# Shorter PSUM lifetimes for the routing and tile-planning steps of a grouped mixture-of-experts macaron kernel

A Trainium2 kernel in Tile, reviewed for correctness before it was run.

## The reference

~~~python
import numpy as np
import jax
import jax.numpy as jnp
def _softmax(x, axis=-1):
    return jax.nn.softmax(x, axis=axis)
def _gelu(x):
    return jax.nn.gelu(x, approximate=True)
def _silu(x):
    return jax.nn.silu(x)
def _sigmoid(x):
    return jax.nn.sigmoid(x)
def _layernorm(x, axis=-1, eps=1e-05):
    m = jnp.mean(x, axis=axis, keepdims=True)
    v = jnp.var(x, axis=axis, keepdims=True)
    return (x - m) / jnp.sqrt(v + eps)
def _scatter_add(tgt, idx, src, axis=0):
    return tgt.at[idx].add(src)
def _segment_sum(src, seg, n):
    return jax.ops.segment_sum(src, seg, n)
kernel_name = 'mk_macaron_d1_jaxref_r8_ae60fc'
def setup_inputs(seed: int=0):
    np.random.seed(seed)
    _w = jnp.asarray
    def _L0_attn_setup():
        import jax, jax.numpy as jnp
        import numpy as np
        DIM = 128
        DIM_HEAD = 16
        HEADS = 8
        EPS = 1e-05
        def rms_norm(x, gamma):
            n = jnp.sqrt(jnp.sum(x * x, axis=-1, keepdims=True))
            return gamma * (x / jnp.maximum(n, 1e-12)) * x.shape[-1] ** 0.5
        def second_taylor_expansion(x):
            d = x.shape[-1]
            x0 = jnp.ones(x.shape[:-1] + (1,), dtype=x.dtype)
            x2 = jnp.einsum('...i,...j->...ij', x, x) * 0.5 ** 0.5
            x2 = x2.reshape(x.shape[:-1] + (d * d,))
            return jnp.concatenate([x0, x, x2], axis=-1)
        key = jax.random.key(seed)
        ks = jax.random.split(key, 4)
        b, n = (4, 1024)
        dim_inner = DIM_HEAD * HEADS
        x = jax.random.normal(ks[0], (b, n, DIM), dtype=jnp.float32)
        gamma = jnp.ones((DIM,), dtype=jnp.float32)
        w_q = jax.random.normal(ks[1], (DIM, dim_inner), dtype=jnp.float32) * DIM ** (-0.5)
        w_kv = jax.random.normal(ks[2], (DIM, dim_inner * 2), dtype=jnp.float32) * DIM ** (-0.5)
        w_out = jax.random.normal(ks[3], (dim_inner, DIM), dtype=jnp.float32) * dim_inner ** (-0.5)
        return {'x': x, 'gamma': gamma, 'w_q': w_q, 'w_kv': w_kv, 'w_out': w_out}
    _L0_attn_in = _L0_attn_setup()
    def _L0_ffn_setup():
        import jax, jax.numpy as jnp
        import numpy as np
        D, H, O, E, TOPK = (128, 512, 128, 8, 2)
        B, L = (2, 256)
        ROUTE_SCALE = 1.0
        key = jax.random.key(seed)
        ks = jax.random.split(key, 7)
        gb = float(np.sqrt(6.0 / (E + D)))
        return {'x': jax.random.normal(ks[0], (B, L, D), dtype=jnp.float32), 'gate_w': jax.random.uniform(ks[1], (E, D), jnp.float32, -gb, gb), 'gate_b': jnp.zeros((E,), jnp.float32), 'w1': jax.random.normal(ks[2], (E, D, H), jnp.float32) * 0.02, 'b1': jnp.zeros((E, H), jnp.float32), 'w2': jax.random.normal(ks[3], (E, H, O), jnp.float32) * 0.02, 'b2': jnp.zeros((E, O), jnp.float32)}
    _L0_ffn_in = _L0_ffn_setup()
    _d = {'L0_attn_x': _L0_attn_in['x'], 'L0_attn_gamma': _L0_attn_in['gamma'], 'L0_attn_w_q': _L0_attn_in['w_q'], 'L0_attn_w_kv': _L0_attn_in['w_kv'], 'L0_attn_w_out': _L0_attn_in['w_out'], 'L0_ffn_gate_w': _L0_ffn_in['gate_w'], 'L0_ffn_gate_b': _L0_ffn_in['gate_b'], 'L0_ffn_w1': _L0_ffn_in['w1'], 'L0_ffn_b1': _L0_ffn_in['b1'], 'L0_ffn_w2': _L0_ffn_in['w2'], 'L0_ffn_b2': _L0_ffn_in['b2']}
    _x0 = _d['L0_attn_x']
    _d['L0_attn_x'] = jax.random.normal(jax.random.fold_in(jax.random.key(seed), 1), (8, 512, 128), dtype=_x0.dtype)
    del _x0
    return _d
def reference(L0_attn_x, L0_attn_gamma, L0_attn_w_q, L0_attn_w_kv, L0_attn_w_out, L0_ffn_gate_w, L0_ffn_gate_b, L0_ffn_w1, L0_ffn_b1, L0_ffn_w2, L0_ffn_b2):
    def _L0_attn_ref(x, gamma, w_q, w_kv, w_out):
        import jax, jax.numpy as jnp
        import numpy as np
        DIM = 128
        DIM_HEAD = 16
        HEADS = 8
        EPS = 1e-05
        def rms_norm(x, gamma):
            n = jnp.sqrt(jnp.sum(x * x, axis=-1, keepdims=True))
            return gamma * (x / jnp.maximum(n, 1e-12)) * x.shape[-1] ** 0.5
        def second_taylor_expansion(x):
            d = x.shape[-1]
            x0 = jnp.ones(x.shape[:-1] + (1,), dtype=x.dtype)
            x2 = jnp.einsum('...i,...j->...ij', x, x) * 0.5 ** 0.5
            x2 = x2.reshape(x.shape[:-1] + (d * d,))
            return jnp.concatenate([x0, x, x2], axis=-1)
        b, n, _ = x.shape
        h, dh = (HEADS, DIM_HEAD)
        normed = rms_norm(x, gamma)
        q = (normed @ w_q).reshape(b, n, h, dh).transpose(0, 2, 1, 3)
        kv = (normed @ w_kv).reshape(b, n, 2, h, dh).transpose(2, 0, 3, 1, 4)
        k, v = (kv[0], kv[1])
        q = q * dh ** (-0.5)
        q = second_taylor_expansion(q)
        k = second_taylor_expansion(k)
        kv_state = jnp.einsum('bhnd,bhne->bhde', k, v)
        k_sum = jnp.sum(k, axis=2)
        den = jnp.einsum('bhnd,bhd->bhn', q, k_sum)
        qk_inv = 1.0 / jnp.maximum(den, EPS)
        out = jnp.einsum('bhnd,bhde->bhne', q, kv_state) * qk_inv[..., None]
        out = out.transpose(0, 2, 1, 3).reshape(b, n, h * dh)
        return out @ w_out
    def _L0_ffn_ref(x, gate_w, gate_b, w1, b1, w2, b2):
        import jax, jax.numpy as jnp
        import numpy as np
        D, H, O, E, TOPK = (128, 512, 128, 8, 2)
        B, L = (2, 256)
        ROUTE_SCALE = 1.0
        Bb, Ll, Dd = x.shape
        N = Bb * Ll
        x_flat = x.reshape(N, Dd)
        logits = x_flat @ gate_w.T + gate_b
        probs = jax.nn.softmax(logits * ROUTE_SCALE, axis=-1)
        topk_vals, topk_idx = jax.lax.top_k(probs, TOPK)
        dense_gate = jnp.zeros((N, E), probs.dtype).at[jnp.arange(N)[:, None], topk_idx].set(topk_vals)
        h = jax.nn.relu(jnp.einsum('nd,edh->neh', x_flat, w1) + b1)
        y = jnp.einsum('neh,eho->neo', h, w2) + b2
        out_flat = jnp.einsum('ne,neo->no', dense_gate, y)
        return out_flat.reshape(Bb, Ll, O)
    x = L0_attn_x
    x = x + 0.5 * _L0_ffn_ref(_layernorm(x, axis=-1), L0_ffn_gate_w, L0_ffn_gate_b, L0_ffn_w1, L0_ffn_b1, L0_ffn_w2, L0_ffn_b2)
    x = x + _L0_attn_ref(_layernorm(x, axis=-1), L0_attn_gamma, L0_attn_w_q, L0_attn_w_kv, L0_attn_w_out)
    x = x + 0.5 * _L0_ffn_ref(_layernorm(x, axis=-1), L0_ffn_gate_w, L0_ffn_gate_b, L0_ffn_w1, L0_ffn_b1, L0_ffn_w2, L0_ffn_b2)
    return x
_drawn_inputs = setup_inputs
def setup_inputs(seed=0):
    import zlib
    import numpy as np
    out = dict(_drawn_inputs(seed))
    spreads = {'L0_attn_gamma': (1.0, 0.2),
     'L0_ffn_gate_b': (0.0, 0.8),
     'L0_ffn_b1': (0.0, 0.49),
     'L0_ffn_b2': (0.0, 0.1)}
    factors = {}
    for name, (base, spread) in spreads.items():
        noise = np.random.default_rng([zlib.crc32(name.encode()), seed]).standard_normal(out[name].shape)
        drawn = base * np.exp(spread * noise) if base else spread * noise
        out[name] = jnp.asarray(drawn.astype(out[name].dtype))
    for name, factor in factors.items():
        out[name] = (out[name] * factor).astype(out[name].dtype)
    return out
~~~

## The kernel before

This version deadlocked:

~~~text
DeadlockException: Deadlock detected!
Tile pt_t0_0_14_1846 (needed by I-1847, InstMatmult from kernel.py::414) is waiting for a slot of tag 'mis' of pool 'ps_mis' (bufs=2); all of that tag's slots are held by pc_t0_1_1811, px_t0_1_1820.
If the tiles on a line above must be live at the same time, raise bufs= for their tag or give some of them another tag.
  line 699, in kernel: with tile.TileContext(nc) as tc:
~~~

~~~python
from contextlib import ExitStack
from itertools import chain
import concourse.bass as bass
import concourse.tile as tile
from concourse import mybir
from concourse.masks import make_identity
from concourse._compat import with_exitstack
F32 = mybir.dt.float32
I32 = mybir.dt.int32
AF = mybir.ActivationFunctionType
ALU = mybir.AluOpType
AX = mybir.AxisListType
PSUM = bass.MemoryType.PSUM
P = 128
HEADS = 8
DH = 16
SLOT = 32
NS = 4
E = 8
LN_EPS = 1e-5
NORM_MIN = 1e-12
DEN_MIN = 1e-5
RSQRT_SEED = float(0x5F3759DF)
N = 256
GROUPS = 2
STEPS = 8
@with_exitstack
def macaron_kernel(ctx: ExitStack, tc: tile.TileContext, x, gamma, w_q, w_kv, w_out, gate_wT, gate_b, w1, b1T, w2, b2, out):
    nc = tc.nc
    B, S, D = x.shape
    H = w1.shape[2]
    T = S // P
    NC = H // P
    GB = B // GROUPS
    GT = GB * T
    NT = (2 * GB * S + E * (N - 1)) // N
    CAP = GB * S + N
    Q = E * NC + 1
    ROWS = E * CAP + N
    const = ctx.enter_context(tc.tile_pool(name="const", bufs=1))
    prep = ctx.enter_context(tc.tile_pool(name="prep", bufs=2))
    work = ctx.enter_context(tc.tile_pool(name="work", bufs=2))
    small = ctx.enter_context(tc.tile_pool(name="small", bufs=3))
    ps_big = ctx.enter_context(tc.tile_pool(name="ps_big", bufs=2, space=PSUM))
    ps_acc = ctx.enter_context(tc.tile_pool(name="ps_acc", bufs=2, space=PSUM))
    ps_mis = ctx.enter_context(tc.tile_pool(name="ps_mis", bufs=2, space=PSUM))
    def psum_misc(name):
        return ps_mis.tile([P, S], F32, tag="mis", name=name)
    def row(t, b):
        return t[b].rearrange("(p t) d -> p t d", t=T)
    x_all = const.tile([P, B * T, D], F32, name="x_all")
    xs = [x_all[:, bass.ts(b, T), :] for b in range(B)]
    gwT = const.tile([P, E], F32, name="gwT")
    gb = const.tile([P, 1, E], F32, name="gb")
    b1s = const.tile([P, E, NC], F32, name="b1s")
    b2rows = const.tile([Q, D], F32, name="b2rows")
    gam = const.tile([P, 1], F32, name="gam")
    wq_raw = const.tile([P, HEADS * DH], F32, name="wq_raw")
    wkv_raw = const.tile([P, 2 * HEADS * DH], F32, name="wkv_raw")
    wo = const.tile([P, D], F32, name="wo")
    nc.sync.dma_start(xs[0], row(x, 0))
    nc.scalar.dma_start(gwT, gate_wT)
    nc.scalar.dma_start(gb[:, 0, :], gate_b.partition_broadcast(P))
    nc.scalar.dma_start(b1s, b1T)
    nc.gpsimd.memset(b2rows, 0.0)
    nc.scalar.dma_start(b2rows[0 : E * NC : NC, :], b2)
    for b in range(1, B):
        nc.sync.dma_start(xs[b], row(x, b))
    nc.sync.dma_start(gam, gamma.rearrange("(d one) -> d one", one=1))
    nc.sync.dma_start(wq_raw, w_q)
    nc.sync.dma_start(wkv_raw, w_kv)
    nc.sync.dma_start(wo, w_out)
    ident = const.tile([P, P], F32, name="ident")
    make_identity(nc, ident)
    all_ones = const.tile([P, P], F32, name="all_ones")
    nc.gpsimd.memset(all_ones, 1.0)
    below = const.tile([P, P], F32, name="below")
    nc.gpsimd.affine_select(out=below, in_=all_ones, compare_op=ALU.is_gt, fill=0.0, base=0, pattern=[[1, P]], channel_multiplier=-1)
    region = const.tile([P, 1, E], F32, name="region")
    for e in range(E):
        nc.gpsimd.memset(region[:, :, e : e + 1], float(e * CAP))
    iota_n = const.tile([P, NT], F32, name="iota_n")
    iota_i = const.tile([P, NT], I32, name="iota_i")
    nc.gpsimd.iota(iota_i, pattern=[[1, NT]], base=0, channel_multiplier=0)
    nc.vector.tensor_copy(iota_n, iota_i)
    before = const.tile([Q, Q], F32, name="before")
    qi = const.tile([Q, 3], I32, name="qi")
    qf = const.tile([Q, 3], F32, name="qf")
    nc.gpsimd.iota(qi[:, 0:1], pattern=[[0, 1]], base=0, channel_multiplier=1)
    nc.vector.tensor_scalar(qi[:, 1:2], qi[:, 0:1], NC.bit_length() - 1, None, ALU.arith_shift_right)
    nc.vector.tensor_scalar(qi[:, 2:3], qi[:, 0:1], NC - 1, None, ALU.bitwise_and)
    nc.vector.tensor_copy(qf, qi)
    lead = const.tile([Q, 1], F32, name="lead")
    nc.vector.tensor_scalar(lead, qf[:, 2:3], 0.0, None, ALU.is_equal)
    qe = const.tile([Q, Q], I32, name="qe")
    nc.gpsimd.iota(qe, pattern=[[1, Q]], base=0, channel_multiplier=0)
    nc.vector.tensor_scalar(qe, qe, NC.bit_length() - 1, None, ALU.arith_shift_right)
    nc.vector.tensor_copy(before, qe)
    nc.vector.tensor_scalar(before, before, qf[:, 1:2], lead, ALU.is_gt, ALU.mult)
    chunk_of = const.tile([Q, NC, NT], F32, name="chunk_of")
    for c in range(NC):
        nc.vector.tensor_scalar(chunk_of[:, c, :], iota_n[0:Q], 0.0, float(c), ALU.mult, ALU.add)
    nc.vector.tensor_scalar(chunk_of, chunk_of, qf[:, 2:3], None, ALU.is_equal)
    last = const.tile([Q, 1], F32, name="last")
    nc.vector.tensor_scalar(last, qf[:, 1:2], float(E), None, ALU.is_equal)
    spare = const.tile([Q, 1], F32, name="spare")
    nc.vector.tensor_scalar(spare, last, 4.0 * NT, None, ALU.mult)
    which = const.tile([Q, 3], F32, name="which")
    nc.vector.tensor_scalar(which[:, 0:1], qf[:, 1:2], lead, None, ALU.mult)
    nc.vector.scalar_tensor_tensor(which[:, 0:1], last, -float(E), which[:, 0:1], ALU.mult, ALU.add)
    nc.vector.tensor_scalar(which[:, 1:2], qf[:, 1:2], float(CAP), None, ALU.mult)
    nc.vector.tensor_copy(which[:, 2:3], lead)
    steps = const.tile([1, 2 * NT], F32, name="steps")
    nc.vector.memset(steps, 0.0)
    nc.vector.tensor_scalar(steps[:, NT : 2 * NT], iota_n[0:1], float(N), None, ALU.mult)
    b1T32 = const.tile([Q, P], F32, name="b1T32")
    def last_on(engine):
        return next(i for i in reversed(nc.cur_bb.bb.instructions) if i.engine == engine)
    def apart(key, i):
        tc.declare_no_dep(i.ins, group=key, reason="rows of their own")
        tc.add_to_no_dep_group(key, i.ins)
    dram = ctx.enter_context(tc.tile_pool(name="dram", bufs=1, space=bass.MemoryType.DRAM))
    xg = [[dram.tile([ROWS, D], F32, name=f"xg{i}_{g}") for g in range(GROUPS)] for i in range(2)]
    yg = [[dram.tile([NT * N, D], F32, name=f"yg{i}_{g}") for g in range(GROUPS)] for i in range(2)]
    choices = [const.tile([P, 2, B * T, E], F32, name=f"choices{i}") for i in range(2)]
    at = [const.tile([P, 2, B * T], F32, name=f"at{i}") for i in range(2)]
    rows = [const.tile([P, 2, B * T], I32, name=f"rows{i}") for i in range(2)]
    yrows = [const.tile([P, 2, B * T], I32, name=f"yrows{i}") for i in range(2)]
    gates = [const.tile([P, 2, B * T], F32, name=f"gates{i}") for i in range(2)]
    runs = {}
    for n in (1, 2):
        runs[n] = const.tile([P, E * n * T], F32, name=f"runs{n}")
        nc.gpsimd.memset(runs[n], 1.0)
        nc.gpsimd.memset(runs[n][:, 0 : E * n * T : n * T], 0.0)
    counts = [[[const.tile([P, E], F32, name=f"counts{i}_{g}_{b}") for b in range(GB + 1)] for g in range(GROUPS)] for i in range(2)]
    nil = const.tile([P, N // P, D], F32, name="nil")
    nc.gpsimd.memset(nil, 0.0)
    for i in range(2):
        for g in range(GROUPS):
            nc.gpsimd.memset(counts[i][g][0], 0.0)
            apart(f"scatter{i}_{g}", nc.scalar.dma_start(xg[i][g][E * CAP : E * CAP + N].rearrange("(p u) d -> p u d", p=P), nil))
    count4 = const.tile([P, NS], F32, name="count4")
    nc.gpsimd.memset(count4, 0.0)
    nc.gpsimd.affine_select(
        out=count4, in_=count4, compare_op=ALU.not_equal, fill=float(S), base=-DH, pattern=[[-SLOT, NS]], channel_multiplier=1
    )
    count = const.tile([P, 1], F32, name="count")
    nc.vector.tensor_reduce(count, count4, AX.X, ALU.add)
    order = const.tile([P, 1, E], F32, name="order")
    for e in range(E):
        nc.gpsimd.memset(order[:, :, e : e + 1], float(E - e))
    ones = const.tile([P, 1], F32, name="ones")
    nc.gpsimd.memset(ones, 1.0)
    vs = [const.tile([P, T, HEADS, SLOT], F32, name=f"v{i}") for i in range(3)]
    for v in vs:
        nc.gpsimd.memset(v, 0.0)
        nc.gpsimd.memset(v[:, :, :, DH : DH + 1], 1.0)
    gam_k = const.tile([P, 1], F32, name="gam_k")
    gam_q = const.tile([P, 1], F32, name="gam_q")
    wq = const.tile([P, 2, NS, 2, DH], F32, name="wq")
    wk = const.tile([P, HEADS * DH], F32, name="wk")
    wv = const.tile([P, HEADS * DH], F32, name="wv")
    wvs = const.tile([P, 2, NS, SLOT], F32, name="wvs")
    nc.gpsimd.memset(wq, 0.0)
    nc.gpsimd.memset(wvs, 0.0)
    def attention_weights():
        nc.vector.tensor_scalar(gam_k, gam, float(D) ** 0.5, None, ALU.mult)
        nc.vector.tensor_scalar(gam_q, gam_k, float(DH) ** -0.5, None, ALU.mult)
        nk = HEADS * DH
        raw_q = wq_raw.rearrange("p (s k d) -> p s k d", s=NS, k=2)
        raw_v = wkv_raw[:, nk : 2 * nk].rearrange("p (s k d) -> p s k d", s=NS, k=2)
        for k in range(2):
            nc.vector.tensor_scalar(wq[:, k, :, k, :], raw_q[:, :, k, :], gam_q, None, ALU.mult)
            nc.vector.tensor_scalar(wvs[:, k, :, 0:DH], raw_v[:, :, k, :], gam_k, None, ALU.mult)
        nc.vector.tensor_scalar(wk, wkv_raw[:, 0:nk], gam_k, None, ALU.mult)
        nc.vector.tensor_scalar(wv, wkv_raw[:, nk : 2 * nk], gam_k, None, ALU.mult)
    pb1 = psum_misc("pb1")
    nc.tensor.transpose(pb1[0 : E * NC, 0:P], b1s.rearrange("p e c -> p (e c)"), ident)
    nc.vector.memset(b1T32, 0.0)
    nc.vector.tensor_copy(b1T32[0 : E * NC, :], pb1[0 : E * NC, 0:P])
    def rsqrt(v, C, name):
        half = small.tile([P, C], I32, tag="rs_half", name=f"rh_{name}")
        nc.vector.tensor_scalar(half, v.bitcast(I32), 1, None, ALU.logical_shift_right)
        seed = small.tile([P, C], I32, tag="rs_seed", name=f"rs_{name}")
        nc.vector.tensor_scalar(seed, half, -1.0, RSQRT_SEED, ALU.mult, ALU.add)
        y = seed.bitcast(F32)
        for i in range(3):
            t = small.tile([P, C], F32, tag="rs_t", name=f"rt_{name}_{i}")
            nc.vector.scalar_tensor_tensor(t, y, -0.5, y, ALU.mult, ALU.mult)
            nc.vector.tensor_tensor(t, t, v, ALU.mult)
            nxt = small.tile([P, C], F32, tag=f"rs_y{i}", name=f"ry_{name}_{i}")
            nc.vector.scalar_tensor_tensor(nxt, t, 1.5, y, ALU.add, ALU.mult)
            y = nxt
        return y
    def normed(xt, C, rms, name):
        stats = small.tile([P, C, 6], F32, tag="stats", name=f"st_{name}")
        mv = small.tile([P, C, 2], F32, tag="mv", name=f"mv_{name}")
        for t in range(C):
            nc.vector.bn_stats(stats[:, t, :], xt[:, t, :])
            nc.vector.bn_aggr(mv[:, t, :], stats[:, t, :])
            if t % T == T - 1:
                yield
        mean, var = mv[:, :, 0], mv[:, :, 1]
        v = small.tile([P, C], F32, tag="veps", name=f"ve_{name}")
        nc.vector.tensor_scalar(v, var, LN_EPS, None, ALU.add)
        r = rsqrt(v, C, f"{name}l")
        if rms:
            n2 = small.tile([P, C], F32, tag="n2", name=f"n2_{name}")
            nc.vector.scalar_tensor_tensor(n2, r, float(D), r, ALU.mult, ALU.mult)
            nc.vector.tensor_tensor(n2, n2, var, ALU.mult)
            nc.vector.tensor_scalar(n2, n2, NORM_MIN * NORM_MIN, None, ALU.max)
            yield
            rn = rsqrt(n2, C, f"{name}r")
            both = small.tile([P, C], F32, tag="both", name=f"rb_{name}")
            nc.vector.tensor_tensor(both, r, rn, ALU.mult)
            r = both
        off = small.tile([P, C], F32, tag="off", name=f"off_{name}")
        nc.vector.scalar_tensor_tensor(off, mean, -1.0, r, ALU.mult, ALU.mult)
        yield
        xn = prep.tile([P, C, D], F32, tag=f"xn{C}" if rms else "xr", name=f"xn_{name}", bufs=2 if rms else 4)
        for t in range(C):
            nc.scalar.activation(xn[:, t, :], xt[:, t, :], AF.Identity, bias=off[:, t : t + 1], scale=r[:, t : t + 1])
            if t % 2 == 1:
                yield
        return xn
    def transposed(xn, b, name):
        pt = psum_misc(f"pt_{name}_{b}")
        for t in range(T):
            nc.tensor.transpose(pt[:, bass.ts(t, P)], xn[:, T * b + t, :], ident)
        xnT = prep.tile([P, S], F32, tag="xnT", name=f"xnT_{name}_{b}", bufs=3)
        nc.scalar.copy(xnT, pt)
        return xnT
    class Route:
        def __init__(self, b, n, second):
            self.b, self.n, self.s, self.name = b, n, int(second), f"f{int(second)}_{b}"
        def prep(self):
            name, b, n, s = self.name, self.b, self.n, self.s
            g, c = divmod(b, GB)
            count = counts[s][g]
            C = n * T
            cols = slice(b * T, b * T + C)
            xn = yield from normed(x_all[:, cols, :], C, False, name)
            xnT = []
            for i in range(n):
                xnT.append(transposed(xn, i, name))
                yield
            pl = psum_misc(f"pl_{name}")
            for i in range(n):
                for t in range(T):
                    nc.tensor.matmul(pl[:, bass.ts(i * T + t, E)], lhsT=xnT[i][:, bass.ts(t, P)], rhs=gwT, start=True, stop=True)
            def bc(a):
                return a.unsqueeze(2).to_broadcast([P, C, E])
            def new(tag, shape=(P, C, E)):
                return small.tile(list(shape), F32, tag=tag, name=f"{tag}_{name}")
            lg = new("lg")
            nc.vector.tensor_tensor(lg, pl[:, 0 : C * E].rearrange("p (t e) -> p t e", e=E), gb.to_broadcast([P, C, E]), ALU.add)
            m = new("m", (P, C))
            nc.vector.tensor_reduce(m, lg, AX.X, ALU.max)
            nc.vector.tensor_tensor(lg, lg, bc(m), ALU.subtract)
            ex = new("ex")
            yield
            nc.scalar.activation(ex, lg, AF.Exp)
            yield
            sm = new("sm", (P, C))
            nc.vector.tensor_reduce(sm, ex, AX.X, ALU.add)
            rs = new("rsm", (P, C))
            nc.vector.reciprocal(rs, sm)
            pr = new("pr")
            nc.vector.tensor_tensor(pr, ex, bc(rs), ALU.mult)
            chose, gate = choices[s][:, :, cols], gates[s][:, :, cols]
            def first_max(p, k):
                w = chose[:, k]
                nc.vector.tensor_reduce(gate[:, k], p, AX.X, ALU.max)
                nc.vector.tensor_tensor(w, p, bc(gate[:, k]), ALU.is_equal)
                nc.vector.tensor_tensor(w, w, order.to_broadcast([P, C, E]), ALU.mult)
                top = new(f"top{k}", (P, C))
                nc.vector.tensor_reduce(top, w, AX.X, ALU.max)
                nc.vector.tensor_tensor(w, w, bc(top), ALU.is_equal)
                return w
            one = first_max(pr, 0)
            yield
            rest = new("rest")
            nc.vector.scalar_tensor_tensor(
                rest.rearrange("p t e -> p (t e)"), one.rearrange("p t e -> p (t e)"), -2.0, pr.rearrange("p t e -> p (t e)"), ALU.mult, ALU.add
            )
            two = first_max(rest, 1)
            nc.vector.tensor_scalar(gate, gate, 0.5, None, ALU.mult)
            yield
            took = new("took", (P, E, C))
            nc.vector.tensor_tensor(took.rearrange("p e t -> p t e"), one, two, ALU.add)
            upto = new("upto", (P, E, C))
            nc.vector.tensor_tensor_scan(
                upto.rearrange("p e t -> p (e t)"), runs[n], took.rearrange("p e t -> p (e t)"), 0.0, ALU.mult, ALU.add
            )
            prior = new("prior", (P, E, C))
            nc.vector.tensor_tensor(prior, upto, took, ALU.subtract)
            nc.vector.tensor_tensor(count[c + n], count[c], upto[:, :, C - 1], ALU.add)
            yield
            pp = psum_misc(f"pp_{name}")[:, 0 : C * E]
            nc.tensor.matmul(pp, lhsT=below, rhs=took.rearrange("p e t -> p (e t)"), start=True, stop=False)
            nc.tensor.matmul(pp, lhsT=all_ones, rhs=prior.rearrange("p e t -> p (e t)"), start=False, stop=False)
            nc.tensor.matmul(pp, lhsT=all_ones, rhs=count[c].unsqueeze(2).to_broadcast([P, E, C]), start=False, stop=True)
            yield
            place = new("place")
            nc.vector.tensor_tensor(place, pp.rearrange("p (e t) -> p t e", e=E), region.to_broadcast([P, C, E]), ALU.add)
            both = new("sel", (P, 2, C, E))
            nc.vector.tensor_tensor(both, chose, place.unsqueeze(1).to_broadcast([P, 2, C, E]), ALU.mult)
            nc.vector.tensor_reduce(at[s][:, :, cols], both, AX.X, ALU.add)
            nc.vector.tensor_copy(rows[s][:, :, cols], at[s][:, :, cols])
            yield
            for t in range(C):
                for k in range(2):
                    i = nc.gpsimd.indirect_dma_start(
                        xg[s][g], bass.IndirectOffsetOnAxis(rows[s][:, k, b * T + t : b * T + t + 1], 0), xn[:, t, :], None
                    )
                    apart(f"scatter{s}_{g}", i)
                if t % 2 == 1:
                    yield
    class Tiles:
        def __init__(self, second, g):
            self.s, self.g = int(second), g
            self.name = f"t{self.s}_{g}"
            self.x, self.w, self.xT, self.h, self.yT = {}, {}, {}, {}, {}
        def plan(self):
            s, g, name = self.s, self.g, self.name
            count = counts[s][g][GB]
            crep = small.tile([P, Q], F32, tag="crep", name=f"crep_{name}")
            nc.vector.memset(crep, 0.0)
            nc.vector.tensor_copy(
                crep[:, 0 : E * NC].rearrange("p (e c) -> p e c", c=NC), count.unsqueeze(2).to_broadcast([P, E, NC])
            )
            pc = psum_misc(f"pc_{name}")
            nc.tensor.matmul(pc[:, 0:E], lhsT=all_ones, rhs=count, start=True, stop=True)
            pn = psum_misc(f"pn_{name}")
            nc.tensor.matmul(pn[0:Q, 0:1], lhsT=crep, rhs=ones, start=True, stop=True)
            yield
            ni = small.tile([Q, 1], I32, tag="ni", name=f"ni_{name}")
            nc.vector.tensor_scalar(ni, pn[0:Q, 0:1], float(N - 1), None, ALU.add)
            nc.vector.tensor_scalar(ni, ni, N.bit_length() - 1, None, ALU.arith_shift_right)
            nt = small.tile([Q, 1], F32, tag="nt", name=f"nt_{name}")
            nc.vector.tensor_tensor(nt, ni, spare, ALU.add)
            px = psum_misc(f"px_{name}")
            nc.tensor.matmul(px[0:Q, 0:1], lhsT=before, rhs=nt, start=True, stop=True)
            yield
            lo = small.tile([Q, 1], F32, tag="lo", name=f"lo_{name}")
            nc.vector.tensor_copy(lo, px[0:Q, 0:1])
            hi = small.tile([Q, 1], F32, tag="hi", name=f"hi_{name}")
            nc.vector.tensor_tensor(hi, lo, nt, ALU.add)
            take = small.tile([Q, NT], F32, tag="take", name=f"take_{name}")
            nc.vector.tensor_scalar(take, iota_n[0:Q], lo, None, ALU.is_ge)
            nc.vector.scalar_tensor_tensor(take, iota_n[0:Q], hi, take, ALU.is_lt, ALU.mult)
            take4 = small.tile([Q, NC, NT], F32, tag="take4", name=f"take4_{name}")
            nc.vector.tensor_tensor(take4, chunk_of, take.unsqueeze(1).to_broadcast([Q, NC, NT]), ALU.mult)
            ev = small.tile([Q, 2], F32, tag="ev", name=f"ev_{name}")
            nc.vector.tensor_copy(ev[:, 0:1], which[:, 0:1])
            nc.vector.scalar_tensor_tensor(ev[:, 1:2], lo, -float(N), which[:, 1:2], ALU.mult, ALU.add)
            nc.vector.tensor_tensor(ev[:, 1:2], ev[:, 1:2], which[:, 2:3], ALU.mult)
            yield
            pe = psum_misc(f"pe_{name}")
            nc.tensor.matmul(pe[0:1, 0:NT], lhsT=ev[:, 0:1], rhs=take, start=True, stop=True)
            nc.tensor.matmul(pe[0:1, NT : 2 * NT], lhsT=ev[:, 1:2], rhs=take, start=True, stop=True)
            yield
            self.regs = prep.tile([1, 2 * NT], I32, tag="regs", name=f"regs_{name}")
            nc.vector.tensor_tensor(self.regs, pe[0:1, 0 : 2 * NT], steps, ALU.add)
            nc.vector.tensor_scalar(self.regs[:, NT:], self.regs[:, NT:], float(E * CAP), None, ALU.min)
            ends = prep.tile([1, E], I32, tag="ends", name=f"ends_{name}")
            nc.vector.tensor_tensor(ends, pc[0:1, 0:E], region[0:1, 0, :], ALU.add)
            for e in range(E):
                r = nc.sync.value_load(ends[0:1, e : e + 1], min_val=0, max_val=ROWS - N)
                i = nc.sync.dma_start(xg[s][g][bass.ds(r, N)].rearrange("(p u) d -> p u d", p=P), nil)
                apart(f"scatter{s}_{g}", i)
            yield
            pb = psum_misc(f"pb_{name}")
            nc.tensor.matmul(pb[:, 0 : NC * NT], lhsT=b1T32, rhs=take4.rearrange("q c n -> q (c n)"), start=True, stop=True)
            nc.tensor.matmul(pb[:, NC * NT : (NC + 1) * NT], lhsT=b2rows, rhs=take, start=True, stop=True)
            yield
            self.bias = prep.tile([P, NC + 1, NT], F32, tag="bias", name=f"bias_{name}")
            nc.vector.tensor_copy(self.bias, pb[:, 0 : (NC + 1) * NT].rearrange("p (c n) -> p c n", n=NT))
            n8 = small.tile([P, E], I32, tag="n8", name=f"n8_{name}")
            nc.vector.tensor_scalar(n8, pc[:, 0:E], float(N - 1), None, ALU.add)
            nc.vector.tensor_scalar(n8, n8, N.bit_length() - 1, None, ALU.arith_shift_right)
            t8 = small.tile([P, E], F32, tag="t8", name=f"t8_{name}")
            nc.vector.tensor_copy(t8, n8)
            upto = small.tile([P, E], F32, tag="upto", name=f"upto_{name}")
            nc.vector.tensor_tensor_scan(upto, t8, t8, 0.0, ALU.add, ALU.bypass)
            nc.vector.tensor_tensor(upto, upto, t8, ALU.subtract)
            shift = small.tile([P, E], F32, tag="shift", name=f"shift_{name}")
            nc.vector.scalar_tensor_tensor(shift, upto, float(N), region[:, 0, :], ALU.mult, ALU.subtract)
            yield
            cols = slice(g * GT, (g + 1) * GT)
            moved = work.tile([P, 2, GT, E], F32, tag="moved", name=f"moved_{name}", bufs=1)
            nc.vector.tensor_tensor(
                moved, choices[s][:, :, cols], shift.unsqueeze(1).unsqueeze(1).to_broadcast([P, 2, GT, E]), ALU.mult
            )
            by = small.tile([P, 2, GT], F32, tag="by", name=f"by_{name}")
            nc.vector.tensor_reduce(by, moved, AX.X, ALU.add)
            nc.vector.tensor_tensor(yrows[s][:, :, cols], by, at[s][:, :, cols], ALU.add)
            yield
        def load(self, j):
            name = f"{self.name}_{j}"
            e = nc.sync.value_load(self.regs[0:1, j : j + 1], min_val=0, max_val=E - 1)
            w1t = work.tile([P, H], F32, tag="w1t", name=f"w1t_{name}", bufs=4)
            nc.sync.dma_start(w1t, w1[bass.ds(e, 1)].rearrange("one p h -> p (one h)"))
            self.x[j] = work.tile([P, N // P, D], F32, tag="xt", name=f"xt_{name}", bufs=4)
            r = nc.sync.value_load(self.regs[0:1, NT + j : NT + j + 1], min_val=0, max_val=E * CAP)
            nc.sync.dma_start(self.x[j], xg[self.s][self.g][bass.ds(r, N)].rearrange("(p u) d -> p u d", p=P))
            w2t = work.tile([P, NC, D], F32, tag="w2t", name=f"w2t_{name}", bufs=4)
            nc.sync.dma_start(w2t, w2[bass.ds(e, 1)].rearrange("one (c p) o -> p (one c) o", p=P))
            self.w[j] = w1t, w2t
        def turn(self, j):
            name = f"{self.name}_{j}"
            pt = psum_misc(f"pt_{name}")
            for u in range(N // P):
                nc.tensor.transpose(pt[:, bass.ts(u, P)], self.x[j][:, u, :], ident)
            self.xT[j] = work.tile([P, N], F32, tag="xT", name=f"xT_{name}", bufs=3)
            nc.vector.tensor_copy(self.xT[j], pt[:, 0:N])
        def first(self, j):
            name = f"{self.name}_{j}"
            self.h[j] = []
            for c in range(NC):
                if c == 0:
                    ph = ps_big.tile([P, NC, N], F32, tag="big", name=f"ph_{name}")
                nc.tensor.matmul(ph[:, c], lhsT=self.w[j][0][:, bass.ts(c, P)], rhs=self.xT[j], start=True, stop=True)
                h = work.tile([P, N], F32, tag="h", name=f"h_{name}_{c}", bufs=10)
                bias = self.bias[:, c, j : j + 1]
                if c % 2 == 0:
                    nc.scalar.activation(h, ph[:, c], AF.Relu, bias=bias)
                else:
                    nc.vector.tensor_scalar(h, ph[:, c], bias, 0.0, ALU.add, ALU.max)
                self.h[j].append(h)
        def second(self, j):
            name = f"{self.name}_{j}"
            py = ps_acc.tile([P, N], F32, tag="acc", name=f"py_{name}")
            for c in range(NC):
                nc.tensor.matmul(py, lhsT=self.w[j][1][:, c, :], rhs=self.h[j][c], start=(c == 0), stop=(c == NC - 1))
            self.yT[j] = work.tile([P, N], F32, tag="yT", name=f"yT_{name}", bufs=3)
            nc.scalar.activation(self.yT[j], py, AF.Identity, bias=self.bias[:, NC, j : j + 1])
        def back(self, j):
            name = f"{self.name}_{j}"
            pb = psum_misc(f"py_{name}")
            for u in range(N // P):
                nc.tensor.transpose(pb[:, bass.ts(u, P)], self.yT[j][:, bass.ts(u, P)], ident)
            y = work.tile([P, N // P, D], F32, tag="y", name=f"y_{name}", bufs=3)
            nc.vector.tensor_copy(y.rearrange("p u d -> p (u d)"), pb[:, 0:N])
            nc.sync.dma_start(yg[self.s][self.g][bass.ts(j, N)].rearrange("(p u) d -> p u d", p=P), y)
    def tiles(groups, sides):
        seq = [(t, j) for t in groups for j in range(NT)]
        L = len(seq)
        going = []
        for n in range(-3, L + 1):
            if n + 3 < L and seq[n + 3][1] == 0:
                for s in going:
                    yield from s
                going = []
            for lag, stage in ((3, "load"), (2, "turn"), (1, "first"), (0, "second"), (-1, "back")):
                if 0 <= n + lag < L:
                    t, j = seq[n + lag]
                    getattr(t, stage)(j)
            if n >= 0 and n % NT == 0 and n < L:
                going += sides[n // NT]
            for _ in range(2):
                going = [s for s in going if next(s, going) is not going]
            yield
        for s in going:
            yield from s
    class Attention:
        def __init__(self, b):
            self.b, self.name = b, f"a_{b}"
        def prep(self):
            name = self.name
            xnT = transposed(self.xn, self.at, name)
            yield
            self.q = []
            for k in range(3):
                w = wk if k == 2 else wq[:, k].rearrange("p s k d -> p (s k d)")
                pq = psum_misc(f"pq_{name}_{k}")
                nc.tensor.matmul(pq, lhsT=w, rhs=xnT, start=True, stop=True)
                t = prep.tile([P, S], F32, tag=f"q{k}", name=f"q{k}_{name}")
                nc.scalar.copy(t, pq)
                self.q.append(t)
                if k == 1:
                    yield
            yield
            self.v = vs[self.b % 3]
            pv = psum_misc(f"pv_{name}")
            for t in range(T):
                nc.tensor.matmul(pv[:, bass.ts(t, P)], lhsT=xnT[:, bass.ts(t, P)], rhs=wv, start=True, stop=True)
            nc.vector.tensor_copy(
                self.v.rearrange("p t h s -> p (t h) s")[:, :, 0:DH], pv.rearrange("p (n d) -> p n d", d=DH)
            )
            xsum = small.tile([P, 1], F32, tag="xsum", name=f"xsum_{name}")
            nc.vector.tensor_reduce(xsum, xnT, AX.X, ALU.add)
            pc = psum_misc(f"pc_{name}")
            for k in range(2):
                nc.tensor.matmul(pc[:, k : k + 1], lhsT=wvs[:, k].rearrange("p s d -> p (s d)"), rhs=xsum, start=True, stop=True)
            self.sums = small.tile([P, 2], F32, tag="sums", name=f"sums_{name}")
            nc.vector.tensor_scalar(self.sums, pc[:, 0:2], count, None, ALU.add)
            self.late, self.av = [], {}
            self.o = work.tile([P, T, HEADS, DH], F32, tag="on", name=f"on_{name}")
            yield
        def step(self, i):
            k, t = divmod(i, T)
            name = f"{self.name}_{i}"
            pss = []
            for j in range(NS):
                if j % 2 == 0:
                    ps = ps_big.tile([P, 2, S], F32, tag="big", name=f"ps_{name}_{j}")
                    pss.append(ps)
                rows = bass.ts(j, SLOT)
                nc.tensor.matmul(ps[:, j % 2], lhsT=self.q[2][rows, bass.ts(t, P)], rhs=self.q[k][rows, :], start=True, stop=True)
            ws = []
            for j in range(2):
                w = work.tile([P, 2, S], F32, tag="w", name=f"w_{name}_{j}", bufs=6)
                if j == 1 and t == T - 1:
                    s1 = work.tile([P, 2, S], F32, tag="s1", name=f"s1_{name}")
                    nc.vector.tensor_scalar(s1, pss[j], 1.0, None, ALU.add)
                    nc.vector.tensor_tensor(w, s1, s1, ALU.mult)
                else:
                    nc.scalar.activation(w, pss[j], AF.Square, bias=ones)
                ws.append(w)
            if t == 0:
                self.av[k] = ps_acc.tile([P, S], F32, tag="acc", name=f"pav_{name}")
            self.run_late()
            def values():
                for j in range(NS):
                    nc.tensor.matmul(
                        self.av[k][bass.ts(j, SLOT), :], lhsT=self.v[:, t, 2 * j + k, :], rhs=ws[j // 2][:, j % 2], start=(t == 0), stop=(t == T - 1)
                    )
                if t == T - 1:
                    return lambda: self.divided(k)
            self.late.append(values)
        def run_late(self):
            self.late = [n for f in self.late if (n := f())]
        def divided(self, k):
            name = f"{self.name}_{k}"
            o = work.tile([P, S], F32, tag="o", name=f"o_{name}")
            nc.scalar.activation(o, self.av[k], AF.Identity, bias=self.sums[:, k : k + 1])
            pd = psum_misc(f"pd_{name}")
            for t in range(T):
                nc.tensor.transpose(pd[:, bass.ts(t, P)], o[:, bass.ts(t, P)], ident)
            pd = pd.rearrange("p (t s d) -> p t s d", t=T, s=NS)
            d = small.tile([P, T, NS], F32, tag="d", name=f"d_{name}")
            nc.vector.tensor_scalar(d, pd[:, :, :, DH], 2.0 * DEN_MIN, None, ALU.max)
            nc.vector.reciprocal(d, d)
            nc.vector.tensor_tensor(
                self.o.rearrange("p t (s k) d -> p t s k d", k=2)[:, :, :, k, :],
                pd[:, :, :, 0:DH],
                d.unsqueeze(3).to_broadcast([P, T, NS, DH]),
                ALU.mult,
            )
        def tail(self):
            self.run_late()
            yield
            self.run_late()
            yield
            pt = psum_misc(f"po_t_{self.name}")
            for t in range(T):
                nc.tensor.transpose(pt[:, bass.ts(t, P)], self.o[:, t].rearrange("p h d -> p (h d)"), ident)
            oT = work.tile([P, S], F32, tag="oT", name=f"oT_{self.name}")
            nc.scalar.copy(oT, pt)
            yield
            po = psum_misc(f"po_{self.name}")
            for t in range(T):
                nc.tensor.matmul(po[:, bass.ts(t, P)], lhsT=oT[:, bass.ts(t, P)], rhs=wo, start=True, stop=True)
            xt = xs[self.b].rearrange("p t d -> p (t d)")
            nc.vector.tensor_tensor(xt, po, xt, ALU.add)
            yield
    def gathered(b, s):
        y = work.tile([P, T, 2, D], F32, tag="yk", name=f"yk_{s}_{b}", bufs=3)
        for t in range(T):
            for k in range(2):
                nc.gpsimd.indirect_dma_start(
                    y[:, t, k], None, yg[s][b // GB], bass.IndirectOffsetOnAxis(yrows[s][:, k, b * T + t : b * T + t + 1], 0)
                )
        return y
    def combine(b, s, y):
        for t in range(T):
            for k in range(2):
                xt = xs[b][:, t, :]
                nc.vector.scalar_tensor_tensor(xt, y[:, t, k], gates[s][:, k, b * T + t : b * T + t + 1], xt, ALU.mult, ALU.add)
    def ready(group):
        ys = [gathered(u.b, 0) for u in group]
        for _ in range(3):
            yield
        for u, y in zip(group, ys):
            combine(u.b, 0, y)
            yield
        b, n = group[0].b, len(group)
        xn = yield from normed(x_all[:, b * T : (b + n) * T, :], n * T, True, f"a_{b}")
        for i, u in enumerate(group):
            u.xn, u.at = xn, i
        yield
    def done(b):
        y = gathered(b, 1)
        for _ in range(3):
            yield
        combine(b, 1, y)
        nc.sync.dma_start(row(out, b), xs[b])
        yield
    def all_of(*parts):
        for p in parts:
            for _ in p:
                pass
    def in_turn(parts):
        going, parts = [], list(parts)
        while going or parts:
            if parts:
                going.append(parts.pop(0))
            going = [g for g in going if next(g, going) is not going]
            yield
    units = [Attention(b) for b in range(B)]
    experts = [[Tiles(s, g) for g in range(GROUPS)] for s in (False, True)]
    attention_weights()
    all_of(in_turn(Route(b, 2, False).prep() for b in range(0, GB, 2)), experts[0][0].plan())
    all_of(
        tiles(
            experts[0],
            (
                [chain(in_turn(Route(b, 2, False).prep() for b in range(GB, B, 2)), experts[0][1].plan())],
                [chain(ready(units[0:1]), units[0].prep(), ready(units[1:2]))],
            ),
        )
    )
    routes = {1: 2, 3: 2, 5: 2}
    ending, streams = iter(()), []
    for b, unit in enumerate(units):
        if b % 2 == 0 and b + 2 < B:
            streams.append(ready(units[b + 2 : b + 4]))
        if b + 1 < B:
            streams.append(units[b + 1].prep())
        for i in range(STEPS):
            unit.step(i)
            next(ending, None)
            if i >= 1:
                for part in streams:
                    next(part, None)
        all_of(*streams)
        streams = []
        all_of(ending) if b in (1, 3, 5) else None
        ending = chain(ending, unit.tail())
        if b in routes:
            ending = chain(ending, Route(b + 1 - routes[b], routes[b], True).prep())
        if b == GB - 1:
            ending = chain(ending, experts[1][0].plan())
    all_of(
        tiles(
            experts[1],
            (
                [chain(ending, Route(B - 2, 2, True).prep(), experts[1][1].plan())],
                [done(b) for b in range(GB)],
            ),
        ),
        in_turn(done(b) for b in range(GB, B)),
    )
    last = {}
    for i in list(nc.cur_bb.bb.instructions):
        if i.engine in last:
            tc.add_manual_dep(
                i, last[i.engine].name, mybir.DependencyInfo(mybir.DependencyClass.NoSync, mybir.DependencyReason.DATA), reason="order of the source"
            )
        last[i.engine] = i
def kernel(
    L0_attn_x,
    L0_attn_gamma,
    L0_attn_w_q,
    L0_attn_w_kv,
    L0_attn_w_out,
    L0_ffn_gate_w,
    L0_ffn_gate_b,
    L0_ffn_w1,
    L0_ffn_b1,
    L0_ffn_w2,
    L0_ffn_b2,
):
    import numpy as np
    import concourse.bacc as bacc
    from concourse.bass_utils import run_bass_kernel_spmd
    b1 = np.asarray(L0_ffn_b1)
    ins = {
        "x": L0_attn_x,
        "gamma": L0_attn_gamma,
        "w_q": L0_attn_w_q,
        "w_kv": L0_attn_w_kv,
        "w_out": L0_attn_w_out,
        "gate_wT": np.asarray(L0_ffn_gate_w).T,
        "gate_b": L0_ffn_gate_b,
        "w1": L0_ffn_w1,
        "b1T": b1.reshape(b1.shape[0], -1, P).transpose(2, 0, 1),
        "w2": L0_ffn_w2,
        "b2": L0_ffn_b2,
    }
    nc = bacc.Bacc("TRN2", target_bir_lowering=False, num_devices=1)
    arrays, args = {}, []
    for name, a in ins.items():
        a = np.ascontiguousarray(a)
        arrays[f"in_{name}_dram"] = a
        args.append(nc.dram_tensor(f"in_{name}_dram", a.shape, mybir.dt.from_np(a.dtype), kind="ExternalInput").ap())
    args.append(nc.dram_tensor("out_0_dram", arrays["in_x_dram"].shape, F32, kind="ExternalOutput").ap())
    with tile.TileContext(nc) as tc:
        macaron_kernel(tc, *args)
    r = run_bass_kernel_spmd(nc, [arrays], core_ids=[0])
    return r.results[0]["out_0_dram"]
~~~

## The change

The previous build ran out of slots in the two-buffer `mis` PSUM tag, because `plan()` kept its count and prefix tiles alive across yields while expert tiles were interleaved. The change makes every `mis` tile be filled and drained within a single generator step. The per-expert counts are copied once to an SBUF tile `c8`, from which both `ends` and `n8` are computed. The zero-row DMAs at the end of each expert region move up to the point where `ends` is known.

~~~diff
--- before.py
+++ after.py
@@ -299,9 +299,8 @@
             pp = psum_misc(f"pp_{name}")[:, 0 : C * E]
             nc.tensor.matmul(pp, lhsT=below, rhs=took.rearrange("p e t -> p (e t)"), start=True, stop=False)
             nc.tensor.matmul(pp, lhsT=all_ones, rhs=prior.rearrange("p e t -> p (e t)"), start=False, stop=False)
             nc.tensor.matmul(pp, lhsT=all_ones, rhs=count[c].unsqueeze(2).to_broadcast([P, E, C]), start=False, stop=True)
-            yield
             place = new("place")
             nc.vector.tensor_tensor(place, pp.rearrange("p (e t) -> p t e", e=E), region.to_broadcast([P, C, E]), ALU.add)
             both = new("sel", (P, 2, C, E))
             nc.vector.tensor_tensor(both, chose, place.unsqueeze(1).to_broadcast([P, 2, C, E]), ALU.mult)
@@ -330,19 +329,26 @@
                 crep[:, 0 : E * NC].rearrange("p (e c) -> p e c", c=NC), count.unsqueeze(2).to_broadcast([P, E, NC])
             )
             pc = psum_misc(f"pc_{name}")
             nc.tensor.matmul(pc[:, 0:E], lhsT=all_ones, rhs=count, start=True, stop=True)
+            c8 = small.tile([P, E], F32, tag="c8", name=f"c8_{name}")
+            nc.vector.tensor_copy(c8, pc[:, 0:E])
+            ends = prep.tile([1, E], I32, tag="ends", name=f"ends_{name}")
+            nc.vector.tensor_tensor(ends, c8[0:1], region[0:1, 0, :], ALU.add)
             pn = psum_misc(f"pn_{name}")
             nc.tensor.matmul(pn[0:Q, 0:1], lhsT=crep, rhs=ones, start=True, stop=True)
-            yield
             ni = small.tile([Q, 1], I32, tag="ni", name=f"ni_{name}")
             nc.vector.tensor_scalar(ni, pn[0:Q, 0:1], float(N - 1), None, ALU.add)
             nc.vector.tensor_scalar(ni, ni, N.bit_length() - 1, None, ALU.arith_shift_right)
             nt = small.tile([Q, 1], F32, tag="nt", name=f"nt_{name}")
             nc.vector.tensor_tensor(nt, ni, spare, ALU.add)
+            for e in range(E):
+                r = nc.sync.value_load(ends[0:1, e : e + 1], min_val=0, max_val=ROWS - N)
+                i = nc.sync.dma_start(xg[s][g][bass.ds(r, N)].rearrange("(p u) d -> p u d", p=P), nil)
+                apart(f"scatter{s}_{g}", i)
+            yield
             px = psum_misc(f"px_{name}")
             nc.tensor.matmul(px[0:Q, 0:1], lhsT=before, rhs=nt, start=True, stop=True)
-            yield
             lo = small.tile([Q, 1], F32, tag="lo", name=f"lo_{name}")
             nc.vector.tensor_copy(lo, px[0:Q, 0:1])
             hi = small.tile([Q, 1], F32, tag="hi", name=f"hi_{name}")
             nc.vector.tensor_tensor(hi, lo, nt, ALU.add)
@@ -358,27 +364,20 @@
             yield
             pe = psum_misc(f"pe_{name}")
             nc.tensor.matmul(pe[0:1, 0:NT], lhsT=ev[:, 0:1], rhs=take, start=True, stop=True)
             nc.tensor.matmul(pe[0:1, NT : 2 * NT], lhsT=ev[:, 1:2], rhs=take, start=True, stop=True)
-            yield
             self.regs = prep.tile([1, 2 * NT], I32, tag="regs", name=f"regs_{name}")
             nc.vector.tensor_tensor(self.regs, pe[0:1, 0 : 2 * NT], steps, ALU.add)
             nc.vector.tensor_scalar(self.regs[:, NT:], self.regs[:, NT:], float(E * CAP), None, ALU.min)
-            ends = prep.tile([1, E], I32, tag="ends", name=f"ends_{name}")
-            nc.vector.tensor_tensor(ends, pc[0:1, 0:E], region[0:1, 0, :], ALU.add)
-            for e in range(E):
-                r = nc.sync.value_load(ends[0:1, e : e + 1], min_val=0, max_val=ROWS - N)
-                i = nc.sync.dma_start(xg[s][g][bass.ds(r, N)].rearrange("(p u) d -> p u d", p=P), nil)
-                apart(f"scatter{s}_{g}", i)
             yield
             pb = psum_misc(f"pb_{name}")
             nc.tensor.matmul(pb[:, 0 : NC * NT], lhsT=b1T32, rhs=take4.rearrange("q c n -> q (c n)"), start=True, stop=True)
             nc.tensor.matmul(pb[:, NC * NT : (NC + 1) * NT], lhsT=b2rows, rhs=take, start=True, stop=True)
-            yield
             self.bias = prep.tile([P, NC + 1, NT], F32, tag="bias", name=f"bias_{name}")
             nc.vector.tensor_copy(self.bias, pb[:, 0 : (NC + 1) * NT].rearrange("p (c n) -> p c n", n=NT))
+            yield
             n8 = small.tile([P, E], I32, tag="n8", name=f"n8_{name}")
-            nc.vector.tensor_scalar(n8, pc[:, 0:E], float(N - 1), None, ALU.add)
+            nc.vector.tensor_scalar(n8, c8, float(N - 1), None, ALU.add)
             nc.vector.tensor_scalar(n8, n8, N.bit_length() - 1, None, ALU.arith_shift_right)
             t8 = small.tile([P, E], F32, tag="t8", name=f"t8_{name}")
             nc.vector.tensor_copy(t8, n8)
             upto = small.tile([P, E], F32, tag="upto", name=f"upto_{name}")
~~~

## The check

The check is the build for the chip, then a run in the instruction-level simulator with its race detector on. The run must end, and the outputs must be finite and agree with the reference within bounds. The ways it can end:

A. it passes
B. a data race: two accesses to the same memory (SBUF, PSUM or DRAM) that nothing orders, a PSUM bank conflict among them
C. a semaphore race: a wait that different increments can meet, or an increment or clear that is not ordered with a wait and can change what the wait sees
D. deadlock or hang: instructions wait on each other for ever, whether the build finds the cycle, the simulator stops, or the run times out
E. NaN or inf turns up in an output or on the way
F. wrong values: finite, but they differ from the reference by more than the check allows
G. a read of memory that was never written or still holds another tile's data, or an access out of bounds
H. the build refuses the kernel: no space, an operand or instruction that the hardware rules do not allow, or a check of the builder such as low-precision accumulation
I. the chip stops the program with an error

## The review, before the run

The closing loop adds a `NoSync` edge between consecutive instructions of each engine (`reason="order of the source"`), so every engine runs in source order. A slot wait is therefore fatal when the slot can only be freed by a later instruction of the same engine.

**`mis` (2 slots).** In `plan()`, `pc` is now read by `c8`, `pn` by `ni`, `px` by `lo`, `pe` by `regs` and `pb` by `self.bias`, with no yield between fill and read. `pp` in `Route.prep` is treated the same way. `pt`, `pl`, `pq`, `pv`, `pd`, `po` and the tiles of `turn` and `back` were already closed within one step. The reported cycle is gone.

**Moved code.** `c8` has three buffers and one plan runs at a time. `ends` adds two SBUF operands that start at partition 0. The zero rows start at `e*CAP + count`. With count ≤ 2048 and CAP = 2304 they stay inside the region and apart from the scattered rows. The plan is chained after its routes. Safe.

**PSUM space.** `ps_big` takes 2×2 banks, `ps_acc` 2 and `ps_mis` 2, which is exactly 8.

**SBUF tags, live counts.**
- `w`: 2 pending from the previous unit plus 4, against 6.
- `xnT`: 2 from a route plus 1 from attention, against 3.
- `w2t`: 4 of 4. `h`: 8 of 10. `regs` and `bias`: 2 of 2.
- `sums`: 3 of 3. `on`: 2 of 2. `rs_y2`: 3 of 3.
- `yk`: four `done` streams share 3 slots. Only the Pool queue waits, and the `combine` calls on Vector free a slot without needing it. Safe.

**`acc` (2 slots), the place to trust least.** Within one unit, `divided(0)` runs before the first write of `av[1]`, so a unit holds one slot at a time. The `av[1]` of a unit is released only by the first two steps of its `tail()`: `values` for step 7, then `divided(1)`. Those sit in `ending`, which advances once per attention step and is drained only by `all_of(ending) if b in (1, 3, 5) else None`.

Counting the last stretch:
- After b=5, `ending` is `tail(5)` with 4 yields, then `Route(4, 2, True).prep()`.
- With C=8 that route now has 2+1+4 yields in `normed`, 2 for the transposes, 6 up to `rows` and 4 for the scatters. That is 19, so 23 yields stand ahead of `tail(6)`.
- b=6 and b=7 advance `ending` 16 times. Seven route yields remain, so `tail(6)` has not started.
- b=7 is not drained, and `tail(7)` is appended behind.

When the attention loop ends, the `av[1]` tiles of units 6 and 7 hold both `acc` slots. Each still needs its step-7 matmuls on TensorE and its `divided(1)`.

Then `tiles(experts[1], ...)` starts. `ending` is part of `sides[0]`, and `going += sides[n // NT]` runs at n=0 only after that trip's stage loop. The same n=0 trip has already called `second(0)`, which emits matmuls into `py = ps_acc.tile(...)`. Those matmuls need an `acc` slot. They precede, in TensorE's forced order, the `values` matmuls of units 6 and 7 that would free one. TensorE waits on itself, so the builder should report `py_t1_0_0` waiting on tag `acc`, held by two `pav_a_6_*` / `pav_a_7_*` tiles.

Earlier boundaries are safe. Unit 2's tail is drained at the end of b=3 and unit 4's at the end of b=5, while the unit then running uses only the other slot. In the first expert phase no attention tile of tag `acc` exists. The old code had the same hole with 20 route yields; the `mis` failure came earlier in the program and hid it.

**Races, semaphores, numerics.** Tile generates the semaphores. The `apart` rows are disjoint. `c8` is an exact fp32 copy of integer counts. No operand rule is newly at risk, and the earlier version already traced as far as scheduling.

Chances: A 5%, B 1%, C 0.5%, D 90%, E 0.5%, F 1%, G 1%, H 0.5%, I 0.5%.

Forecast: D

## The result

The version deadlocked.

~~~text
DeadlockException: Deadlock detected!
Tile w2t_t1_0_4_6518 (needed by I-6519, InstDMACopy from kernel.py::407) is waiting for a slot of tag 'w2t' of pool 'work' (bufs=4); all of that tag's slots are held by w2t_t1_0_0_6358, w2t_t1_0_1_6382, w2t_t1_0_2_6411, w2t_t1_0_3_6453.
Tile py_t1_0_0_6473 (needed by I-6474, InstMatmult from kernel.py::434) is waiting for a slot of tag 'acc' of pool 'ps_acc' (bufs=2); all of that tag's slots are held by pav_a_6_4_6045, pav_a_7_4_6241.
If the tiles on a line above must be live at the same time, raise bufs= for their tag or give some of them another tag.
  line 698, in kernel: with tile.TileContext(nc) as tc:
~~~

## The repair

A later version passed the same check. Against the failing version:

~~~diff
--- before.py
+++ after.py
@@ -114,11 +114,11 @@
     nc.vector.memset(steps, 0.0)
     nc.vector.tensor_scalar(steps[:, NT : 2 * NT], iota_n[0:1], float(N), None, ALU.mult)
     b1T32 = const.tile([Q, P], F32, name="b1T32")
-    def last_on(engine):
-        return next(i for i in reversed(nc.cur_bb.bb.instructions) if i.engine == engine)
+    alone = set()
     def apart(key, i):
         tc.declare_no_dep(i.ins, group=key, reason="rows of their own")
         tc.add_to_no_dep_group(key, i.ins)
+        alone.add(i.ins.name)
     dram = ctx.enter_context(tc.tile_pool(name="dram", bufs=1, space=bass.MemoryType.DRAM))
     xg = [[dram.tile([ROWS, D], F32, name=f"xg{i}_{g}") for g in range(GROUPS)] for i in range(2)]
     yg = [[dram.tile([NT * N, D], F32, name=f"yg{i}_{g}") for g in range(GROUPS)] for i in range(2)]
@@ -635,8 +635,14 @@
                     next(part, None)
         all_of(*streams)
         streams = []
-        all_of(ending) if b in (1, 3, 5) else None
-        ending = chain(ending, unit.tail())
+        if b in routes:
+            all_of(ending)
+            ending = iter(())
+        part = unit.tail()
+        if b == B - 1:
+            next(part)
+            next(part)
+        ending = chain(part, ending)
         if b in routes:
             ending = chain(ending, Route(b + 1 - routes[b], routes[b], True).prep())
         if b == GB - 1:
@@ -651,13 +657,16 @@
         ),
         in_turn(done(b) for b in range(GB, B)),
     )
-    last = {}
+    last, fixed = {}, {}
     for i in list(nc.cur_bb.bb.instructions):
-        if i.engine in last:
+        before_it = (fixed if i.name in alone else last).get(i.engine)
+        if before_it is not None:
             tc.add_manual_dep(
-                i, last[i.engine].name, mybir.DependencyInfo(mybir.DependencyClass.NoSync, mybir.DependencyReason.DATA), reason="order of the source"
+                i, before_it, mybir.DependencyInfo(mybir.DependencyClass.NoSync, mybir.DependencyReason.DATA), reason="order of the source"
             )
-        last[i.engine] = i
+        last[i.engine] = i.name
+        if i.name not in alone:
+            fixed[i.engine] = i.name
 def kernel(
     L0_attn_x,
     L0_attn_gamma,
~~~

## Which parts matter

Each of these was run through the same check:

- only the part of the repair at lines 117 to 118 (from `def last_on(engine):`) of the failing version: deadlocked, as before
- only the part of the repair at lines 638 to 639 (from `all_of(ending) if b in (1, 3, 5) else None`) of the failing version: passed the check

## Why

**The lines.** The change clears the reported `mis` cycle, but the build then stops on a different tag. The fault is in lines the change did not touch: `all_of(ending) if b in (1, 3, 5) else None`, then `ending = chain(ending, unit.tail())`. They leave the tails of units 6 and 7 behind a long route when the second expert phase begins.

**What holds a slot.** `step` allocates `self.av[k]` in `ps_acc` when `t == 0`. A tile named `pav_a_6_4` therefore belongs to step 4, which is k=1. After step 7, `self.late` still holds the `values` closure of that step. The first advance of `tail()` emits its four matmuls, and the second emits `divided(1)`, whose activation is the last read of the tile.

**The count.** After b=5, `ending` is `tail(5)` with 4 yields, then `Route(4, 2, True).prep()` with 7 (`normed`), 2 (transposes), 6 (to `rows`) and 4 (scatters), so 19. That puts 23 yields ahead of `tail(6)`. Units 6 and 7 advance `ending` once per step, 16 times in all. Seven route yields remain, and `tail(7)` is queued behind `tail(6)`.

**The code order.**
1. The first writes of `pav_a_6_4` and `pav_a_7_4` take both `acc` slots.
2. `tiles(experts[1], ...)` begins. At n=0 its stage loop calls `second(0)`, which writes `py_t1_0_0`, the third `acc` tile.
3. Only after that stage loop does `going += sides[n // NT]` admit `ending`. The last matmuls into the two `pav` tiles and their `divided(1)` come later still.

The closing loop ties each instruction to the previous one on its engine. The matmul into `py_t1_0_0` is the waiter. The `values` matmuls that must run before the holders can be released stand behind it on TensorE, so TensorE waits on itself.

**The `w2t` line is a consequence.** Loads 0 to 3 come first, `second(0)` at n=0 next, and load 4 at n=1 last. Load 4 needs the slot of `w2t_t1_0_0`, whose reader is the blocked `second(0)`.

**The repair.** The part at lines 638 to 639 passed on its own, so it is the cure. `ending = chain(part, ending)` puts each new tail in front of what is pending, so `tail(6)` runs in the first steps of unit 7. For `b == B - 1`, two calls of `next(part)` emit the step-7 matmuls and `divided(1)` of unit 7 before `tiles` starts. Both releases now precede `py_t1_0_0` in source order. The cycle is removed rather than hidden, since the order edges and the slot count stay as they were.

The part at lines 117 to 118 alone deadlocked as before; it drops the unused `last_on` and records names in `alone`, which nothing then reads. The changed closing loop is not needed either, since the 638 part passed without it. It loosens order only for names in `alone`, which are DMAs, so TensorE order would stay fixed (not run by itself).

**Not settled.** The runs do not separate the two halves of the curing part. By the code, either half alone frees one slot before `py_t1_0_0` (not run). The earlier version has the same hole with 20 route yields. Its `mis` failure was the one reported, so no run shows the `acc` cycle there.

## On a chip

The build stops, so no program reaches a chip. If these waits were emitted in this order the kernel would hang: the Trainium skill's page "PSUM — Partial Sum Buffer" says matmuls start and complete in program order, and its page "Debugging Trainium Hangs" names an unsatisfiable set of waits as a cause of hangs.

## The review in hindsight

The review was right in letter, tag, waiter and holders. The deciding step was counting generator advances against yields: "23 yields stand ahead of `tail(6)`" against "advance `ending` 16 times". The second was noticing that `going += sides[n // NT]` runs only after that trip's stage loop, so `second(0)` precedes the tails in TensorE's order. It looked past the edited lines to a pool the change never touched.

It did not foresee the `w2t` line of the message. Its count "`w2t`: 4 of 4" still holds, because that wait ends once `second(0)` has run. No real flaw affects the forecast.

## What to carry to other kernels

When a deadlock over one tag has been fixed, recount the slots of every other tag through the rest of the program, because the next cycle may lie in code the change left alone. Where work is emitted by generators that advance a fixed number of times, count yields against advances at each phase boundary and ask which tiles still await their last reader. With each engine held to source order, check that neither that reader nor any instruction it depends on stands, on its own engine, behind the first write that needs the slot or behind work that waits for that write.
